# A change to a kernel

A Trainium2 kernel in Tile for eight cores. Each change is traced through the code before it is run; then its result is given, and at the end why.

## The reference

~~~python
import numpy as np
import jax
import jax.numpy as jnp
def _softmax(x, axis=-1):
    return jax.nn.softmax(x, axis=axis)
def _gelu(x):
    return jax.nn.gelu(x, approximate=True)
def _silu(x):
    return jax.nn.silu(x)
def _sigmoid(x):
    return jax.nn.sigmoid(x)
def _layernorm(x, axis=-1, eps=1e-05):
    m = jnp.mean(x, axis=axis, keepdims=True)
    v = jnp.var(x, axis=axis, keepdims=True)
    return (x - m) / jnp.sqrt(v + eps)
def _scatter_add(tgt, idx, src, axis=0):
    return tgt.at[idx].add(src)
def _segment_sum(src, seg, n):
    return jax.ops.segment_sum(src, seg, n)
kernel_name = 'mk_seq_preln_d1_jaxref_r8_8e1583'
def setup_float32(seed: int=0):
    np.random.seed(seed)
    _w = jnp.asarray
    def _L0_attn_setup():
        import jax, jax.numpy as jnp
        import numpy as np
        import math
        D_MODEL = 128
        N_HEADS = 16
        HEAD_DIM = D_MODEL // N_HEADS
        def rotary_embedding(dim, seq_len):
            inv_freq = 1.0 / 10000.0 ** (jnp.arange(0, dim, 2, dtype=jnp.float32) / dim)
            t = jnp.arange(seq_len, dtype=jnp.float32)
            freqs = t[:, None] * inv_freq[None, :]
            return jnp.concatenate((freqs, freqs), axis=-1)
        def apply_rope(x, rope):
            x1 = x[..., ::2]
            x2 = x[..., 1::2]
            ang = rope[..., ::2]
            c, s = (jnp.cos(ang), jnp.sin(ang))
            o1 = x1 * c - x2 * s
            o2 = x1 * s + x2 * c
            return jnp.stack((o1, o2), axis=-1).reshape(x.shape)
        key = jax.random.key(0)
        ks = jax.random.split(key, 9)
        d = D_MODEL
        sc = 1.0 / math.sqrt(d)
        return {'x': jax.random.normal(ks[0], (2, 256, d), dtype=jnp.float32), 'Wq': jax.random.normal(ks[1], (d, d), dtype=jnp.float32) * sc, 'bq': jax.random.normal(ks[2], (d,), dtype=jnp.float32) * 0.02, 'Wk': jax.random.normal(ks[3], (d, d), dtype=jnp.float32) * sc, 'bk': jax.random.normal(ks[4], (d,), dtype=jnp.float32) * 0.02, 'Wv': jax.random.normal(ks[5], (d, d), dtype=jnp.float32) * sc, 'bv': jax.random.normal(ks[6], (d,), dtype=jnp.float32) * 0.02, 'Wo': jax.random.normal(ks[7], (d, d), dtype=jnp.float32) * sc, 'bo': jax.random.normal(ks[8], (d,), dtype=jnp.float32) * 0.02}
    _L0_attn_in = _L0_attn_setup()
    def _L0_ffn_setup():
        import jax, jax.numpy as jnp
        import numpy as np
        D_MODEL, FF_DIM = (128, 256)
        N_SHARED, N_ROUTED, TOP_K = (1, 8, 2)
        BATCH, SEQ = (2, 256)
        key = jax.random.key(0)
        ks = jax.random.split(key, 8)
        init = lambda k, shape: jax.random.normal(k, shape, jnp.float32) * 0.02
        x = jax.random.normal(ks[0], (BATCH, SEQ, D_MODEL), jnp.float32)
        Wg = init(ks[1], (D_MODEL, N_ROUTED))
        Ws1 = init(ks[2], (D_MODEL, FF_DIM))
        Ws3 = init(ks[3], (D_MODEL, FF_DIM))
        Ws2 = init(ks[4], (FF_DIM, D_MODEL))
        We1 = init(ks[5], (N_ROUTED, D_MODEL, FF_DIM))
        We3 = init(ks[6], (N_ROUTED, D_MODEL, FF_DIM))
        We2 = init(ks[7], (N_ROUTED, FF_DIM, D_MODEL))
        return {'x': x, 'Wg': Wg, 'Ws1': Ws1, 'Ws3': Ws3, 'Ws2': Ws2, 'We1': We1, 'We3': We3, 'We2': We2}
    _L0_ffn_in = _L0_ffn_setup()
    _d = {'L0_attn_x': _L0_attn_in['x'], 'L0_attn_Wq': _L0_attn_in['Wq'], 'L0_attn_bq': _L0_attn_in['bq'], 'L0_attn_Wk': _L0_attn_in['Wk'], 'L0_attn_bk': _L0_attn_in['bk'], 'L0_attn_Wv': _L0_attn_in['Wv'], 'L0_attn_bv': _L0_attn_in['bv'], 'L0_attn_Wo': _L0_attn_in['Wo'], 'L0_attn_bo': _L0_attn_in['bo'], 'L0_ffn_Wg': _L0_ffn_in['Wg'], 'L0_ffn_Ws1': _L0_ffn_in['Ws1'], 'L0_ffn_Ws3': _L0_ffn_in['Ws3'], 'L0_ffn_Ws2': _L0_ffn_in['Ws2'], 'L0_ffn_We1': _L0_ffn_in['We1'], 'L0_ffn_We3': _L0_ffn_in['We3'], 'L0_ffn_We2': _L0_ffn_in['We2']}
    _x0 = _d['L0_attn_x']
    _d['L0_attn_x'] = jax.random.normal(jax.random.fold_in(jax.random.key(0), 1), (16, 256, 128), dtype=_x0.dtype)
    del _x0
    return _d
def reference_float32(L0_attn_x, L0_attn_Wq, L0_attn_bq, L0_attn_Wk, L0_attn_bk, L0_attn_Wv, L0_attn_bv, L0_attn_Wo, L0_attn_bo, L0_ffn_Wg, L0_ffn_Ws1, L0_ffn_Ws3, L0_ffn_Ws2, L0_ffn_We1, L0_ffn_We3, L0_ffn_We2):
    def _L0_attn_ref(x, Wq, bq, Wk, bk, Wv, bv, Wo, bo):
        import jax, jax.numpy as jnp
        import numpy as np
        import math
        D_MODEL = 128
        N_HEADS = 16
        HEAD_DIM = D_MODEL // N_HEADS
        def rotary_embedding(dim, seq_len):
            inv_freq = 1.0 / 10000.0 ** (jnp.arange(0, dim, 2, dtype=jnp.float32) / dim)
            t = jnp.arange(seq_len, dtype=jnp.float32)
            freqs = t[:, None] * inv_freq[None, :]
            return jnp.concatenate((freqs, freqs), axis=-1)
        def apply_rope(x, rope):
            x1 = x[..., ::2]
            x2 = x[..., 1::2]
            ang = rope[..., ::2]
            c, s = (jnp.cos(ang), jnp.sin(ang))
            o1 = x1 * c - x2 * s
            o2 = x1 * s + x2 * c
            return jnp.stack((o1, o2), axis=-1).reshape(x.shape)
        B, S, d = x.shape
        H, Dh = (N_HEADS, HEAD_DIM)
        q = (x @ Wq + bq).reshape(B, S, H, Dh).transpose(0, 2, 1, 3)
        k = (x @ Wk + bk).reshape(B, S, H, Dh).transpose(0, 2, 1, 3)
        v = (x @ Wv + bv).reshape(B, S, H, Dh).transpose(0, 2, 1, 3)
        rope = rotary_embedding(Dh, S)
        q = apply_rope(q, rope)
        k = apply_rope(k, rope)
        scores = jnp.einsum('bhqd,bhkd->bhqk', q, k) / math.sqrt(Dh)
        attn = jax.nn.softmax(scores, axis=-1)
        out = jnp.einsum('bhqk,bhkd->bhqd', attn, v)
        out = out.transpose(0, 2, 1, 3).reshape(B, S, d)
        return out @ Wo + bo
    def _L0_ffn_ref(x, Wg, Ws1, Ws3, Ws2, We1, We3, We2):
        import jax, jax.numpy as jnp
        import numpy as np
        D_MODEL, FF_DIM = (128, 256)
        N_SHARED, N_ROUTED, TOP_K = (1, 8, 2)
        BATCH, SEQ = (2, 256)
        B, S, d = x.shape
        E = Wg.shape[1]
        xf = x.reshape(-1, d)
        T = xf.shape[0]
        gates = jax.nn.sigmoid(xf @ Wg)
        vals, idx = jax.lax.top_k(gates, TOP_K)
        vals = vals / vals.sum(axis=-1, keepdims=True)
        w = jnp.zeros((T, E), x.dtype).at[jnp.arange(T)[:, None], idx].add(vals)
        shared = jax.nn.silu(xf @ Ws1) * (xf @ Ws3) @ Ws2
        h = jax.nn.silu(jnp.einsum('td,edf->tef', xf, We1)) * jnp.einsum('td,edf->tef', xf, We3)
        routed = jnp.einsum('tef,efd,te->td', h, We2, w)
        out = (shared + routed) / (N_SHARED + TOP_K)
        return out.reshape(B, S, d)
    x = L0_attn_x
    x = x + _L0_attn_ref(_layernorm(x, axis=-1), L0_attn_Wq, L0_attn_bq, L0_attn_Wk, L0_attn_bk, L0_attn_Wv, L0_attn_bv, L0_attn_Wo, L0_attn_bo)
    x = x + _L0_ffn_ref(_layernorm(x, axis=-1), L0_ffn_Wg, L0_ffn_Ws1, L0_ffn_Ws3, L0_ffn_Ws2, L0_ffn_We1, L0_ffn_We3, L0_ffn_We2)
    return x
_drawn_inputs = setup_float32
def setup_float32(seed=0):
    import zlib
    import numpy as np
    out = dict(_drawn_inputs(seed))
    spreads = {}
    factors = {'L0_attn_bq': 8.0,
     'L0_attn_bk': 8.0,
     'L0_attn_bo': 2.721,
     'L0_ffn_Wg': 8.0,
     'L0_ffn_Ws1': 8.0,
     'L0_ffn_Ws3': 8.0,
     'L0_ffn_Ws2': 8.0,
     'L0_ffn_We1': 8.0,
     'L0_ffn_We3': 8.0,
     'L0_ffn_We2': 8.0}
    for name, (base, spread) in spreads.items():
        noise = np.random.default_rng([zlib.crc32(name.encode()), seed]).standard_normal(out[name].shape)
        drawn = base * np.exp(spread * noise) if base else spread * noise
        out[name] = jnp.asarray(drawn.astype(out[name].dtype))
    for name, factor in factors.items():
        out[name] = (out[name] * factor).astype(out[name].dtype)
    return out
def setup_inputs():
    return {k: jnp.asarray(v).astype(jnp.bfloat16) for k, v in setup_float32(0).items()}
def reference(**inputs):
    out = reference_float32(**{k: v.astype(jnp.float32) for k, v in inputs.items()})
    return jax.tree.map(lambda v: v.astype(jnp.bfloat16), out)
~~~

## The kernel

This version passes the check below.

~~~python
import numpy as np
from concourse import mybir
BF = mybir.dt.bfloat16
HF = mybir.dt.float16
F32 = mybir.dt.float32
ACT = mybir.ActivationFunctionType
OP = mybir.AluOpType
ET = mybir.EngineType
H, DH, S, D, FF, E = 16, 8, 256, 128, 256, 8
SCALE = 1.0 / float(np.sqrt(DH))
def input_shard_spec():
    return {"L0_attn_x": (("core_a", "core_b", "hbm"), None, None)}
def _constants():
    p = np.arange(128)
    t = np.arange(2)
    pos = (2 * p[None, :] + t[:, None]).reshape(-1).astype(np.float32)
    inv = (1.0 / 10000.0 ** (np.arange(0, DH, 2, dtype=np.float32) / DH)).astype(np.float32)
    pair = (p % 8) // 2
    freq = np.where(pair % 2 == 0, inv[0], inv[2]).astype(np.float32)
    ang = freq[:, None] * pos[None, :]
    sign = np.where(p % 2 == 0, -1.0, 1.0).astype(np.float32)
    mask = np.zeros((128, 4), np.float32)
    mask[p, (p % 32) // 8] = 1.0
    return np.concatenate([np.eye(128, dtype=np.float32), mask, np.cos(ang), np.sin(ang) * sign[:, None]],
                          axis=1).astype(np.float16)
def kernel(tc, ins, outs):
    nc = tc.nc
    V, A, G, T, SP = nc.vector, nc.scalar, nc.gpsimd, nc.tensor, nc.sync
    x = ins["L0_attn_x"]
    out = outs[0]
    cb_d = nc.inline_tensor(_constants(), name="cb_tab")
    with tc.sbuf_pool(name="const", bufs=1) as cp, tc.sbuf_pool(name="work", bufs=2) as wp, \
            tc.psum_pool(name="pM", bufs=2) as pM, tc.psum_pool(name="pA", bufs=1) as pA, \
            tc.manual_schedule(engines={ET.PE, ET.Activation, ET.DVE, ET.Pool, ET.SP}):
        xs = cp.tile([128, 2, 2, 128], BF, name="xs")
        cb = cp.tile([128, 132], HF, name="cb")
        rope = cp.tile([128, 2, 256], HF, name="rope")
        W = {n: cp.tile([128, 128], BF, name="W" + n) for n in "qkvo"}
        brow = cp.tile([128, 4, 128], BF, name="brow")
        Wg = cp.tile([128, 8], BF, name="Wg")
        W1 = cp.tile([128, 9, 256], BF, name="W1")
        W3 = cp.tile([128, 9, 256], BF, name="W3")
        W2 = cp.tile([128, 9, 2, 128], BF, name="W2")
        def ldx(s):
            SP.dma_start(out=xs[:, s], in_=x[s, :, :].rearrange("(p t) d -> p t d", t=2))
        def ldw(n):
            SP.dma_start(out=W[n][:], in_=ins["L0_attn_W" + n][:, :])
        ldx(0)
        SP.dma_start(out=cb[:], in_=cb_d[:, 0:132])
        ldw("k")
        ldw("q")
        SP.dma_start(out=rope[:].rearrange("p a b -> p (a b)"), in_=cb_d[:, 132:644])
        ldw("v")
        ldx(1)
        ldw("o")
        SP.dma_start(out=Wg[:], in_=ins["L0_ffn_Wg"][:, :])
        SP.dma_start(out=W1[:, 8], in_=ins["L0_ffn_Ws1"][:, :])
        SP.dma_start(out=W3[:, 8], in_=ins["L0_ffn_Ws3"][:, :])
        SP.dma_start(out=W2[:, 8], in_=ins["L0_ffn_Ws2"][:, :].rearrange("(p c) d -> p c d", c=2))
        for h in range(2):
            es = slice(4 * h, 4 * h + 4)
            SP.dma_start(out=W1[:, es], in_=ins["L0_ffn_We1"][es].rearrange("e d f -> d e f"))
            SP.dma_start(out=W3[:, es], in_=ins["L0_ffn_We3"][es].rearrange("e d f -> d e f"))
            SP.dma_start(out=W2[:, es], in_=ins["L0_ffn_We2"][es].rearrange("e (p c) d -> p e c d", c=2))
        ident = cb[:, 0:128]
        warm = cp.tile([128, 128], BF, name="warm")
        tiny = cp.tile([128, 4], F32, name="tiny")
        V.memset(warm[:], 0.0)
        V.memset(tiny[:], 1.0)
        eps = cp.tile([128, 1], F32, name="eps")
        V.memset(eps[:], 1e-5)
        V.memset(brow[:], 0.0)
        A.activation(tiny[:, 2:3], tiny[:, 0:1], ACT.Sqrt)
        for i, n in enumerate("kqvo"):
            G.dma_start(out=brow[0:1, i], in_=ins["L0_attn_b" + n][:].unsqueeze(0))
        ones = cp.tile([128, 256], HF, name="ones")
        G.memset(ones[:], 1.0)
        mhalf = cp.tile([128, 2], F32, name="mhalf")
        G.memset(mhalf[:], -0.5)
        mask = cp.tile([128, 4, 256], HF, name="mask")
        Wsw = {n: cp.tile([128, 128], BF, name="Wsw" + n) for n in "kq"}
        bsw = cp.tile([128, 2, 128], BF, name="bsw")
        G.memset(bsw[:], 0.0)
        def swaps(n, i):
            d2 = Wsw[n][:].rearrange("p (a b) -> p a b", b=2)
            s2 = W[n][:].rearrange("p (a b) -> p a b", b=2)
            bd = bsw[0:1, i].rearrange("p (a b) -> p a b", b=2)
            bs = brow[0:1, i].rearrange("p (a b) -> p a b", b=2)
            for b in range(2):
                G.tensor_copy(d2[:, :, b], s2[:, :, 1 - b])
            for b in range(2):
                G.tensor_copy(bd[:, :, b], bs[:, :, 1 - b])
        swaps("k", 0)
        swaps("q", 1)
        G.tensor_copy(mask[:], cb[:, 128:132].unsqueeze(2).to_broadcast([128, 4, 256]))
        va = cp.tile([128, 2, 2, 16, 9], HF, name="va")
        G.memset(va[:, :, :, :, 8], 1.0)
        gt = [cp.tile([128, 2, 16], F32, name="gt%d" % s) for s in range(2)]
        rp = [cp.tile([128, 2, 8], F32, name="rp%d" % s) for s in range(2)]
        for s in range(2):
            for i in range(8):
                G.memset(gt[s][:, :, 8 + i:9 + i], -1.0 - i)
                if i < 6:
                    G.memset(rp[s][:, :, 2 + i:3 + i], -1.0 - i)
        def pm(name="pm"):
            return pM.tile([128, 512], F32, name="pm")
        warm4 = warm[:].unsqueeze(1).to_broadcast([128, 4, 128])
        wps = pm()
        for _ in range(6):
            T.matmul(wps[:], warm[:], warm4, start=True, stop=True)
        xn = [cp.tile([128, 2, 128], HF, name="xn%d" % s) for s in range(2)]
        xnT = [cp.tile([128, 256], HF, name="xnT%d" % s) for s in range(2)]
        rot = {n: [cp.tile([128, 256], HF, name="rot%s%d" % (n, s)) for s in range(2)] for n in "kq"}
        qm = [cp.tile([128, 4, 256], HF, name="qm%d" % s) for s in range(2)]
        mv1 = [cp.tile([128, 2, 2], F32, name="mv1%d" % s) for s in range(2)]
        rs1 = [cp.tile([128, 2], F32, name="rs1%d" % s) for s in range(2)]
        def stats1(s):
            mv, rs = mv1[s], rs1[s]
            st = wp.tile([128, 2, 6], F32, name="st1")
            for t in range(2):
                V.bn_stats(st[:, t], xs[:, s, t])
            for t in range(2):
                V.bn_aggr(mv[:, t], st[:, t])
            if s == 0:
                sd = wp.tile([128, 2], F32, name="sd")
                A.activation(sd[:], mv[:, :, 1], ACT.Sqrt, bias=eps[:])
                A.activation(tiny[:, 3:4], tiny[:, 0:1], ACT.Exp)
                V.reciprocal(rs[:], sd[:])
            else:
                ve = wp.tile([128, 2], F32, name="ve")
                V.tensor_scalar(ve[:], mv[:, :, 1], 1e-5, None, OP.add)
                G.tensor_tensor(rs[:], ve[:], mhalf[:], OP.pow)
        def norm1(s):
            for t in range(2):
                V.tensor_scalar(xn[s][:, t], xs[:, s, t], mv1[s][:, t, 0:1], rs1[s][:, t:t + 1], OP.subtract, OP.mult)
        def trans(src, dst, eng=None):
            p = pm()
            pb = p[:].bitcast(HF)
            for t in range(2):
                T.transpose(pb[:, t * 128:(t + 1) * 128], src(t), ident)
            if eng is A:
                A.copy(dst[:], pb[:, 0:256])
            else:
                V.tensor_copy(dst[:], pb[:, 0:256])
        def xT(s):
            trans(lambda t: xn[s][:, t], xnT[s])
        pp = {}
        def proj_b(n, s):
            i = "kq".index(n)
            p = pp[n, s] = pm()
            T.matmul(p[:, 0:256], brow[:, i], ones[:], start=True, stop=False, skip_group_check=True)
            T.matmul(p[:, 256:512], bsw[:, i], ones[:], start=False, stop=False, skip_group_check=True)
        def proj_w(n, s):
            p = pp[n, s]
            T.matmul(p[:, 0:256], W[n][:], xnT[s][:], start=False, stop=True, skip_group_check=True)
            T.matmul(p[:, 256:512], Wsw[n][:], xnT[s][:], start=False, stop=True, skip_group_check=True)
        rr = {}
        def ropem(n, s, a, b):
            if (n, s) not in rr:
                rr[n, s] = wp.tile([128, 2, 256], HF, name="r")
            r = rr[n, s]
            pv_ = pp[n, s][:].rearrange("p (h c) -> p h c", h=2)
            V.tensor_tensor(r[:, :, a:b], pv_[:, :, a:b], rope[:, :, a:b], OP.mult)
        def ropea(n, s, a, b):
            r = rr[n, s]
            V.tensor_tensor(rot[n][s][:, a:b], r[:, 0, a:b], r[:, 1, a:b], OP.add)
        def qmask(s, jp):
            V.tensor_tensor(qm[s][:, 2 * jp:2 * jp + 2],
                            rot["q"][s][:].unsqueeze(1).to_broadcast([128, 2, 256]),
                            mask[:, 2 * jp:2 * jp + 2], OP.mult)
        def vproj(s, eng=None):
            p = pm()
            for t in range(2):
                o = p[:, t * 128:(t + 1) * 128]
                T.matmul(o, ones[:, 0:128], brow[:, 2], start=(t == 0), stop=False, skip_group_check=True)
                T.matmul(o, xnT[s][:, t * 128:(t + 1) * 128], W["v"][:], start=False, stop=True,
                         skip_group_check=True)
            (A.copy if eng is A else V.tensor_copy)(
                va[:, s, :, :, 0:8], p[:, 0:256].rearrange("p (t h e) -> p t h e", t=2, h=16))
        oT = [cp.tile([128, 256], HF, name="oT%d" % s) for s in range(2)]
        xn2T = [cp.tile([128, 256], HF, name="xn2T%d" % s) for s in range(2)]
        xw = [cp.tile([128, 9, 256], BF, name="xw%d" % s) for s in range(2)]
        o_ = [cp.tile([128, 2, 16, 8], HF, name="o%d" % s) for s in range(2)]
        xn2 = [cp.tile([128, 2, 128], HF, name="xn2%d" % s) for s in range(2)]
        w = [cp.tile([128, 2, 8], HF, name="w%d" % s) for s in range(2)]
        wT = [cp.tile([16, 128], HF, name="wT%d" % s) for s in range(2)]
        wd = [nc.dram_tensor("wd%d" % s, [16, 128], HF) for s in range(2)]
        wB = [cp.tile([128, 2, 8, 128], HF, name="wB%d" % s) for s in range(2)]
        outsb = cp.tile([128, 2, 2, 128], BF, name="outsb")
        every = [cp.tile([128, 8, n], BF, name="every%d" % i) for i, n in enumerate((256, 128, 128))]
        acc = [pA.tile([128, 512], F32, name="acc%d" % s) for s in range(2)]
        pv = [acc[s][:, 0:288].rearrange("p (t h e) -> p t h e", t=2, h=16) for s in range(2)]
        st2 = {}
        def resid(p, s, t, first, stop):
            T.matmul(p, ident, xs[:, s, t], start=first, stop=False, skip_group_check=True)
            T.matmul(p, ones[:, 0:128], brow[:, 3], start=False, stop=False, skip_group_check=True)
            T.matmul(p, oT[s][:, t * 128:(t + 1) * 128], W["o"][:], start=False, stop=stop, skip_group_check=True)
        def m_rec(s):
            rc = wp.tile([128, 2, 16], F32, name="rc")
            V.reciprocal(rc[:], pv[s][:, :, :, 8])
            st2["rc", s] = rc
        def m_norm(s):
            rc = st2["rc", s]
            V.tensor_tensor(o_[s][:], pv[s][:, :, :, 0:8], rc[:].unsqueeze(3).to_broadcast([128, 2, 16, 8]),
                            OP.mult)
        def m_oT(s, eng=None):
            trans(lambda t: o_[s][:, t].rearrange("p h e -> p (h e)"), oT[s], eng)
        def m_wo(s):
            p = pm()
            for t in range(2):
                resid(p[:, t * 128:(t + 1) * 128], s, t, t == 0, True)
            st2["p", s] = p
        def m_stats(s):
            p = st2["p", s]
            mv = wp.tile([128, 2, 2], F32, name="mv2")
            st = wp.tile([128, 2, 6], F32, name="st2")
            for t in range(2):
                V.bn_stats(st[:, t], p[:, t * 128:(t + 1) * 128])
            for t in range(2):
                V.bn_aggr(mv[:, t], st[:, t])
            ve = wp.tile([128, 2], F32, name="ve")
            V.tensor_scalar(ve[:], mv[:, :, 1], 1e-5, None, OP.add)
            rs = wp.tile([128, 2], F32, name="rs2")
            G.tensor_tensor(rs[:], ve[:], mhalf[:], OP.pow)
            st2["mv", s] = (mv, rs)
        def m_xn2(s):
            p = st2["p", s]
            mv, rs = st2["mv", s]
            for t in range(2):
                V.tensor_scalar(xn2[s][:, t], p[:, t * 128:(t + 1) * 128], mv[:, t, 0:1], rs[:, t:t + 1],
                                OP.subtract, OP.mult)
        def m_x2T(s, eng=None):
            trans(lambda t: xn2[s][:, t], xn2T[s], eng)
            G.tensor_scalar(xw[s][:, 8], xn2T[s][:], 1.0 / 3.0, None, OP.mult)
        def m_gate(s):
            pg = pm()
            for t in range(2):
                T.matmul(pg[:, t * 8:(t + 1) * 8], xn2T[s][:, t * 128:(t + 1) * 128], Wg[:],
                         start=(t == 0), stop=True, skip_group_check=True)
            st2["g", s] = pg
        def m_top2(s):
            pg = st2["g", s]
            g8 = gt[s][:, :, 0:8]
            if s == 0:
                eg = wp.tile([128, 16], F32, name="eg")
                A.activation(eg[:], pg[:, 0:16], ACT.Exp, scale=-1.0)
                e1 = wp.tile([128, 16], F32, name="e1")
                V.tensor_scalar(e1[:], eg[:], 1.0, None, OP.add)
                V.reciprocal(g8, e1[:].rearrange("p (t e) -> p t e", t=2))
            else:
                z0 = wp.tile([128, 16], F32, name="z0")
                V.tensor_scalar(z0[:], pg[:, 0:16], 1e-20, None, OP.is_lt)
                z = wp.tile([128, 16], F32, name="eg")
                V.scalar_tensor_tensor(z[:], pg[:, 0:16], -1e-20, z0[:], OP.is_gt, OP.mult)
                x1 = wp.tile([128, 16], F32, name="e1")
                V.scalar_tensor_tensor(x1[:], z[:], 2e-20, pg[:, 0:16], OP.mult, OP.add)
                sg = wp.tile([128, 16], F32, name="sg")
                A.activation(sg[:], x1[:], ACT.Silu)
                rx = wp.tile([128, 16], F32, name="rx")
                V.reciprocal(rx[:], x1[:])
                V.tensor_tensor(g8, sg[:].rearrange("p (t e) -> p t e", t=2),
                                rx[:].rearrange("p (t e) -> p t e", t=2), OP.mult)
            m8 = wp.tile([128, 2, 8], F32, name="m8")
            for t in range(2):
                V.max(m8[:, t], gt[s][:, t, 0:8])
            V.tensor_copy(rp[s][:, :, 0:2], m8[:, :, 0:2])
            den = wp.tile([128, 2], F32, name="den")
            V.tensor_tensor(den[:], m8[:, :, 0], m8[:, :, 1], OP.add)
            rep = wp.tile([128, 2, 16], F32, name="rep")
            for t in range(2):
                V.match_replace(rep[:, t], rp[s][:, t], gt[s][:, t], 0.0)
            d3 = wp.tile([128, 2], F32, name="d3")
            V.tensor_scalar(d3[:], den[:], 3.0, None, OP.mult)
            df = wp.tile([128, 2, 8], F32, name="df")
            V.tensor_tensor(df[:], g8, rep[:, :, 0:8], OP.subtract)
            rd = wp.tile([128, 2], F32, name="rd")
            V.reciprocal(rd[:], d3[:])
            V.tensor_tensor(w[s][:], df[:], rd[:].unsqueeze(2).to_broadcast([128, 2, 8]), OP.mult)
        def m_wT(s):
            p = pm()
            pb = p[:].bitcast(HF)
            T.transpose(pb[0:16, 0:128], w[s][:].rearrange("p t e -> p (t e)"), ident)
            A.copy(wT[s][:], pb[0:16, 0:128])
            SP.dma_start(out=wd[s][:, :], in_=wT[s][:])
            SP.dma_start(out=wB[s][:].rearrange("p t e n -> p (t e n)"),
                         in_=wd[s][:, :].flatten().unsqueeze(0).to_broadcast([128, 2048]))
        def x_pool(s, e0, e1, eng):
            for t in range(2):
                eng.tensor_tensor(xw[s][:, e0:e1, t * 128:(t + 1) * 128], wB[s][:, t, e0:e1],
                                  xn2T[s][:, t * 128:(t + 1) * 128].unsqueeze(1).to_broadcast([128, e1 - e0, 128]),
                                  OP.mult)
        def m_xw(s, ep):
            pw = pM.tile([128, 2, 256], F32, name="pm")
            for ei in range(2):
                for t in range(2):
                    e = 2 * ep + ei
                    T.matmul(pw[:, ei, t * 128:(t + 1) * 128], w[s][:, t, e:e + 1].to_broadcast([128, 128]),
                             ident, start=True, stop=True, skip_group_check=True)
            V.tensor_tensor(xw[s][:, 2 * ep:2 * ep + 2], pw[:],
                            xn2T[s][:].unsqueeze(1).to_broadcast([128, 2, 256]), OP.mult)
        stats1(0)
        norm1(0)
        proj_b("k", 0)
        xT(0)
        proj_w("k", 0)
        ropem("k", 0, 0, 128)
        proj_b("q", 0)
        proj_w("q", 0)
        ropea("k", 0, 0, 128)
        ropem("q", 0, 0, 256)
        ropea("q", 0, 0, 256)
        qmask(0, 0)
        ropem("k", 0, 128, 256)
        ropea("k", 0, 128, 256)
        qmask(0, 1)
        vproj(0, A)
        units = [(s, gp, jp, kt) for s in range(2) for jp in range(2) for kt in range(2) for gp in range(2)]
        with tc.psum_pool(name="pS", bufs=2) as pS:
            ps_ = {}
            pe_ = {}
            def score(i):
                s, gp, jp, kt = units[i]
                ps = pS.tile([128, 2, 2, 256], F32, name="ps")
                for gi in range(2):
                    g = 2 * gp + gi
                    T.matmul(ps[:, gi], rot["k"][s][32 * g:32 * g + 32, kt * 128:(kt + 1) * 128],
                             qm[s][32 * g:32 * g + 32, 2 * jp:2 * jp + 2, :],
                             start=True, stop=True, tile_position=(32 * g, 0))
                ps_[i] = ps
            def expo(i):
                pe = wp.tile([128, 2, 2, 256], BF, name="pe", bufs=3)
                A.activation(pe[:], ps_[i][:], ACT.Exp, scale=SCALE)
                pe_[i] = pe
            def pvmm(i):
                s, gp, jp, kt = units[i]
                for gi in range(2):
                    for ji in range(2):
                        h = 4 * (2 * gp + gi) + 2 * jp + ji
                        for qt in range(2):
                            T.matmul(pv[s][:, qt, h], pe_[i][:, gi, ji, qt * 128:(qt + 1) * 128],
                                     va[:, s, kt, h], start=(i % 8 == 0 and gi + ji + qt == 0),
                                     stop=(kt == 1), skip_group_check=True)
            def filler(i, n=2):
                s = units[i][0]
                for _ in range(n):
                    T.matmul(acc[s][:, 288:512].rearrange("p (a b) -> p a b", b=112), warm[:],
                             warm[:, 0:112].unsqueeze(1).to_broadcast([128, 2, 112]),
                             start=False, stop=True, skip_group_check=True)
            F2 = lambda i: (lambda: filler(i, 2))
            extra = {
                0: [lambda: stats1(1), lambda: norm1(1)],
                1: [F2(0)],
                2: [F2(1), lambda: xT(1)],
                3: [lambda: proj_b("k", 1), lambda: proj_w("k", 1), lambda: ropem("k", 1, 0, 256),
                    lambda: ropea("k", 1, 0, 256)],
                4: [lambda: proj_b("q", 1), lambda: proj_w("q", 1), lambda: ropem("q", 1, 0, 256),
                    lambda: ropea("q", 1, 0, 256), lambda: qmask(1, 0), lambda: qmask(1, 1)],
                5: [lambda: vproj(1)],
                6: [F2(5)],
                7: [F2(6)],
                8: [lambda: m_rec(0), lambda: m_norm(0)],
                9: [F2(8), lambda: m_oT(0)],
                10: [lambda: m_wo(0), lambda: m_stats(0)],
                11: [F2(10), lambda: m_xn2(0)],
                12: [F2(11), lambda: m_x2T(0)],
                13: [F2(12), lambda: m_gate(0), lambda: m_top2(0)],
                14: [F2(13)],
                15: [F2(14), lambda: m_wT(0), lambda: m_xw(0, 0), lambda: m_xw(0, 1)],
            }
            score(0)
            score(1)
            for i in range(16):
                expo(i)
                if i + 2 < 16:
                    score(i + 2)
                if i > 0:
                    pvmm(i - 1)
                for f in extra.get(i, ()):
                    f()
            pvmm(15)
        A.activation(tiny[:, 2:3], tiny[:, 0:1], ACT.Silu)
        order = [(0, 0, 256, (e,)) for e in (8, 0, 1, 2, 3, 4, 5, 6, 7)]
        for t in range(2):
            order += [(1, t * 128, 128, es) for es in ((8, 0), (1, 2), (3, 4), (5, 6), (7,))]
        NU = len(order)
        y_ = {}
        h1_, h3_, h_ = {}, {}, {}
        with tc.psum_pool(name="pH", bufs=2) as pH:
            def fill(i, Wt, src, name):
                s, n0, nt, es = order[i]
                p = pH.tile([128, 512], F32, name=name)
                v = p[:, 0:len(es) * 2 * nt].rearrange("p (e c n) -> p e c n", e=len(es), c=2)
                for ei, e in enumerate(es):
                    for c in range(2):
                        T.matmul(v[:, ei, c], Wt[:, e].rearrange("p (m c) -> p c m", c=2)[:, c],
                                 src(s, e)[:, n0:n0 + nt], start=True, stop=True, skip_group_check=True)
                return p
            def fill1(i):
                h1_[i] = fill(i, W1, lambda s, e: xn2T[s], "h1")
            def fill3(i):
                h3_[i] = fill(i, W3, lambda s, e: xw[s][:, e], "h3")
            def act(i):
                s, n0, nt, es = order[i]
                n = len(es) * 2 * nt
                sl = wp.tile([128, 512], BF, name="sl", bufs=3)
                A.activation(sl[:, 0:n], h1_[i][:, 0:n], ACT.Silu)
                h = wp.tile([128, 512], BF, name="h", bufs=3)
                V.tensor_tensor(h[:, 0:n], h3_[i][:, 0:n], sl[:, 0:n], OP.mult)
                h_[i] = h[:, 0:n].rearrange("p (e c n) -> p e c n", e=len(es), c=2)
            def ymm(i):
                s, n0, nt, es = order[i]
                if es[0] == 8 and n0 == 0:
                    y_[s] = pA.tile([128, 2, 128], F32, name="acc%d" % s)
                for t in range(nt // 128):
                    tt = n0 // 128 + t
                    if es[0] == 8:
                        resid(y_[s][:, tt], s, tt, tt == 0, False)
                    for ei, e in enumerate(es):
                        for c in range(2):
                            T.matmul(y_[s][:, tt], h_[i][:, ei, c, t * 128:(t + 1) * 128], W2[:, e, c],
                                     start=False, stop=(e == 7 and c == 1), skip_group_check=True)
            def send(k):
                s, t0, nt = ((0, 0, 2), (1, 0, 1), (1, 1, 1))[k]
                V.tensor_copy(outsb[:, s, t0:t0 + nt], y_[s][:, t0:t0 + nt])
                with tc.collective(replica_groups=[list(range(8))], shared_outs=[every[k][:]], sems=1) as cc:
                    (recv,) = cc.sems
                    inc = cc.remote_dma_broadcast_einops(
                        every[k][:], outsb[:, s, t0:t0 + nt].rearrange("p t d -> p (t d)"), remote_sem=recv,
                        repeat="R p f -> S p R f")
                    cc.wait_inc(recv, inc, acquire=[every[k][:]])
                o = out[:, :, :].rearrange("(r s) (p t) d -> s p r t d", s=2, t=2)[s]
                SP.dma_start(out=o[:, :, t0:t0 + nt], in_=every[k][:].rearrange("p r (t d) -> p r t d", t=nt))
            extra2 = {
                0: [lambda: m_rec(1), lambda: m_norm(1)],
                1: [lambda: m_oT(1, A)],
                2: [lambda: m_wo(1), lambda: m_stats(1)],
                3: [lambda: x_pool(0, 4, 6, G), lambda: m_xn2(1)],
                4: [lambda: m_x2T(1, A), lambda: x_pool(0, 6, 8, G)],
                5: [lambda: m_gate(1), lambda: m_top2(1)],
                6: [lambda: m_xw(1, 0)],
                7: [lambda: m_xw(1, 1)],
                9: [lambda: m_xw(1, 2), lambda: send(0)],
                10: [lambda: m_xw(1, 3)],
                14: [lambda: send(1)],
            }
            fill1(0)
            fill3(0)
            for i in range(NU):
                act(i)
                if i + 1 < NU:
                    fill1(i + 1)
                    fill3(i + 1)
                if i > 0:
                    ymm(i - 1)
                for f in extra2.get(i, ()):
                    f()
            ymm(NU - 1)
            send(2)
~~~

## The check

Each version is built for the chip and then run in the instruction-level simulator with its race detector on. The run must end, and the outputs must be finite and agree with the reference within bounds. A version can fail by a data race, a semaphore race, a deadlock, NaN or inf, wrong values, a read of memory that it has not written, or a refusal by the build. The simulator fills memory that was never written with NaN and refuses most reads of bytes that still belong to an earlier tile. Tile gives a tile its slot at its first write; tiles of one tag take their slots in the order in which the code first writes them, while other ready work may be reordered; a deadlock over slots is found when the kernel is built.

## Change 1, to the kernel above

~~~diff
--- before.py
+++ after.py
@@ -52,7 +52,9 @@
         SP.dma_start(out=rope[:].rearrange("p a b -> p (a b)"), in_=cb_d[:, 132:644])
         ldw("v")
         ldx(1)
+        SP.dma_start(out=brow[0:1, 2], in_=ins["L0_attn_bv"][:].unsqueeze(0))
         ldw("o")
+        SP.dma_start(out=brow[0:1, 3], in_=ins["L0_attn_bo"][:].unsqueeze(0))
         SP.dma_start(out=Wg[:], in_=ins["L0_ffn_Wg"][:, :])
         SP.dma_start(out=W1[:, 8], in_=ins["L0_ffn_Ws1"][:, :])
         SP.dma_start(out=W3[:, 8], in_=ins["L0_ffn_Ws3"][:, :])
@@ -65,36 +67,35 @@
         ident = cb[:, 0:128]
         warm = cp.tile([128, 128], BF, name="warm")
         tiny = cp.tile([128, 4], F32, name="tiny")
-        V.memset(warm[:], 0.0)
-        V.memset(tiny[:], 1.0)
         eps = cp.tile([128, 1], F32, name="eps")
-        V.memset(eps[:], 1e-5)
-        V.memset(brow[:], 0.0)
-        A.activation(tiny[:, 2:3], tiny[:, 0:1], ACT.Sqrt)
-        for i, n in enumerate("kqvo"):
-            G.dma_start(out=brow[0:1, i], in_=ins["L0_attn_b" + n][:].unsqueeze(0))
         ones = cp.tile([128, 256], HF, name="ones")
-        G.memset(ones[:], 1.0)
         mhalf = cp.tile([128, 2], F32, name="mhalf")
-        G.memset(mhalf[:], -0.5)
+        va = cp.tile([128, 2, 2, 16, 9], HF, name="va")
         mask = cp.tile([128, 4, 256], HF, name="mask")
         Wsw = {n: cp.tile([128, 128], BF, name="Wsw" + n) for n in "kq"}
         bsw = cp.tile([128, 2, 128], BF, name="bsw")
-        G.memset(bsw[:], 0.0)
-        def swaps(n, i):
+        for i, n in enumerate("kq"):
+            G.dma_start(out=brow[0:1, i], in_=ins["L0_attn_b" + n][:].unsqueeze(0))
+        V.memset(warm[:], 0.0)
+        V.memset(tiny[:], 1.0)
+        V.memset(eps[:], 1e-5)
+        V.memset(brow[:], 0.0)
+        V.memset(bsw[:], 0.0)
+        V.memset(ones[:], 1.0)
+        V.memset(mhalf[:], -0.5)
+        V.memset(va[:, :, :, :, 8], 1.0)
+        A.activation(tiny[:, 2:3], tiny[:, 0:1], ACT.Sqrt)
+        def swap_w(n, eng):
             d2 = Wsw[n][:].rearrange("p (a b) -> p a b", b=2)
             s2 = W[n][:].rearrange("p (a b) -> p a b", b=2)
-            bd = bsw[0:1, i].rearrange("p (a b) -> p a b", b=2)
-            bs = brow[0:1, i].rearrange("p (a b) -> p a b", b=2)
             for b in range(2):
-                G.tensor_copy(d2[:, :, b], s2[:, :, 1 - b])
-            for b in range(2):
-                G.tensor_copy(bd[:, :, b], bs[:, :, 1 - b])
-        swaps("k", 0)
-        swaps("q", 1)
+                eng.tensor_copy(d2[:, :, b], s2[:, :, 1 - b])
+        bd = bsw[0:1].rearrange("p i (a b) -> p i a b", b=2)
+        bs = brow[0:1, 0:2].rearrange("p i (a b) -> p i a b", b=2)
+        for b in range(2):
+            G.tensor_copy(bd[:, :, :, b], bs[:, :, :, 1 - b])
+        swap_w("k", G)
         G.tensor_copy(mask[:], cb[:, 128:132].unsqueeze(2).to_broadcast([128, 4, 256]))
-        va = cp.tile([128, 2, 2, 16, 9], HF, name="va")
-        G.memset(va[:, :, :, :, 8], 1.0)
         gt = [cp.tile([128, 2, 16], F32, name="gt%d" % s) for s in range(2)]
         rp = [cp.tile([128, 2, 8], F32, name="rp%d" % s) for s in range(2)]
         for s in range(2):
@@ -106,8 +107,11 @@
             return pM.tile([128, 512], F32, name="pm")
         warm4 = warm[:].unsqueeze(1).to_broadcast([128, 4, 128])
         wps = pm()
-        for _ in range(6):
-            T.matmul(wps[:], warm[:], warm4, start=True, stop=True)
+        def warmup(n):
+            for _ in range(n):
+                T.matmul(wps[:], warm[:], warm4, start=True, stop=True)
+        warmup(6)
+        acc = [pA.tile([128, 512], F32, name="acc%d" % s) for s in range(2)]
         xn = [cp.tile([128, 2, 128], HF, name="xn%d" % s) for s in range(2)]
         xnT = [cp.tile([128, 256], HF, name="xnT%d" % s) for s in range(2)]
         rot = {n: [cp.tile([128, 256], HF, name="rot%s%d" % (n, s)) for s in range(2)] for n in "kq"}
@@ -147,7 +151,7 @@
         pp = {}
         def proj_b(n, s):
             i = "kq".index(n)
-            p = pp[n, s] = pm()
+            p = pp[n, s] = pm() if s else acc[1 - i]
             T.matmul(p[:, 0:256], brow[:, i], ones[:], start=True, stop=False, skip_group_check=True)
             T.matmul(p[:, 256:512], bsw[:, i], ones[:], start=False, stop=False, skip_group_check=True)
         def proj_w(n, s):
@@ -188,7 +192,6 @@
         wB = [cp.tile([128, 2, 8, 128], HF, name="wB%d" % s) for s in range(2)]
         outsb = cp.tile([128, 2, 2, 128], BF, name="outsb")
         every = [cp.tile([128, 8, n], BF, name="every%d" % i) for i, n in enumerate((256, 128, 128))]
-        acc = [pA.tile([128, 512], F32, name="acc%d" % s) for s in range(2)]
         pv = [acc[s][:, 0:288].rearrange("p (t h e) -> p t h e", t=2, h=16) for s in range(2)]
         st2 = {}
         def resid(p, s, t, first, stop):
@@ -301,11 +304,13 @@
         stats1(0)
         norm1(0)
         proj_b("k", 0)
+        proj_b("q", 0)
         xT(0)
+        swap_w("q", V)
+        warmup(1)
         proj_w("k", 0)
+        proj_w("q", 0)
         ropem("k", 0, 0, 128)
-        proj_b("q", 0)
-        proj_w("q", 0)
         ropea("k", 0, 0, 128)
         ropem("q", 0, 0, 256)
         ropea("q", 0, 0, 256)
@@ -314,6 +319,7 @@
         ropea("k", 0, 128, 256)
         qmask(0, 1)
         vproj(0, A)
+        warmup(6)
         units = [(s, gp, jp, kt) for s in range(2) for jp in range(2) for kt in range(2) for gp in range(2)]
         with tc.psum_pool(name="pS", bufs=2) as pS:
             ps_ = {}
@@ -340,13 +346,13 @@
                             T.matmul(pv[s][:, qt, h], pe_[i][:, gi, ji, qt * 128:(qt + 1) * 128],
                                      va[:, s, kt, h], start=(i % 8 == 0 and gi + ji + qt == 0),
                                      stop=(kt == 1), skip_group_check=True)
-            def filler(i, n=2):
+            def filler(i, n=3):
                 s = units[i][0]
                 for _ in range(n):
                     T.matmul(acc[s][:, 288:512].rearrange("p (a b) -> p a b", b=112), warm[:],
                              warm[:, 0:112].unsqueeze(1).to_broadcast([128, 2, 112]),
                              start=False, stop=True, skip_group_check=True)
-            F2 = lambda i: (lambda: filler(i, 2))
+            F2 = lambda i: (lambda: filler(i, 3))
             extra = {
                 0: [lambda: stats1(1), lambda: norm1(1)],
                 1: [F2(0)],
@@ -363,9 +369,9 @@
                 10: [lambda: m_wo(0), lambda: m_stats(0)],
                 11: [F2(10), lambda: m_xn2(0)],
                 12: [F2(11), lambda: m_x2T(0)],
-                13: [F2(12), lambda: m_gate(0), lambda: m_top2(0)],
+                13: [F2(12), lambda: m_gate(0)],
                 14: [F2(13)],
-                15: [F2(14), lambda: m_wT(0), lambda: m_xw(0, 0), lambda: m_xw(0, 1)],
+                15: [F2(14), lambda: m_top2(0)],
             }
             score(0)
             score(1)
@@ -431,7 +437,7 @@
                 o = out[:, :, :].rearrange("(r s) (p t) d -> s p r t d", s=2, t=2)[s]
                 SP.dma_start(out=o[:, :, t0:t0 + nt], in_=every[k][:].rearrange("p r (t d) -> p r t d", t=nt))
             extra2 = {
-                0: [lambda: m_rec(1), lambda: m_norm(1)],
+                0: [lambda: m_rec(1), lambda: m_norm(1), lambda: m_xw(0, 1)],
                 1: [lambda: m_oT(1, A)],
                 2: [lambda: m_wo(1), lambda: m_stats(1)],
                 3: [lambda: x_pool(0, 4, 6, G), lambda: m_xn2(1)],
@@ -445,6 +451,8 @@
             }
             fill1(0)
             fill3(0)
+            m_wT(0)
+            m_xw(0, 0)
             for i in range(NU):
                 act(i)
                 if i + 1 < NU:
~~~

### Trace

1. Hunks in order.
- SP gains two DMAs, into `brow[0:1, 2]` and `brow[0:1, 3]`, at the weight loads.
- The constants block moves the tile calls up. G's DMAs of `brow` rows 0 and 1 now stand ahead of the memsets. The memsets of `bsw`, `ones`, `mhalf` and `va` go from G to V. `swaps` is split into two joint bias copies and `swap_w`.
- `warmup(n)` keeps `wps` (tag `pm`) alive; `acc` is created earlier.
- `proj_b` for `s == 0` uses `acc[1 - i]` in place of a `pm` tile.
- The start sequence is reordered, with `swap_w("q", V)`, `warmup(1)` and `warmup(6)`.
- Fillers go from 2 to 3 matmuls.
- `m_top2(0)`, `m_wT(0)`, `m_xw(0, 0)` and `m_xw(0, 1)` move later.

2. Who writes `brow`, and in what order? In the code before the change the order is `V.memset(brow[:], 0.0)`, then four G DMAs into partition 0. After it, the order is `SP.dma_start(out=brow[0:1, 2], ...)`, the same for index 3, `G.dma_start(out=brow[0:1, i], ...)` for i = 0 and 1, and only then `V.memset(brow[:], 0.0)`. The tile is `[128, 4, 128]`, so the memset covers partition 0 and all four rows. No later line writes `brow`.

3. Could the memset run ahead of the DMAs? Tile records write-after-write dependencies in the order in which the code issues the accesses. The memset comes last, so it waits for all four DMAs to complete and then clears their bytes. That leaves every byte of `brow` zero on every schedule. It is an ordered overwrite, so there is no race in it, and every byte read later has been written.

4. Who reads the zeros? The copy `G.tensor_copy(bd[:, :, :, b], bs[:, :, :, 1 - b])` follows the memset, so `bsw[0:1]` becomes zero too. `proj_b` multiplies `brow[:, i]` and `bsw[:, i]` by ones: q and k get no bias. `vproj` reads `brow[:, 2]` and `resid` reads `brow[:, 3]`: both add zero. The kernel computes the block with bq, bk, bv and bo all missing.

5. Is the loss large enough to count? `factors` scales bq and bk to about 0.16 and bo to about 0.054; bv stays at 0.02. The residual x has spread near 1, so leaving out bo shifts the input of the second layernorm by about five percent. The FFN weights are scaled by 8 to about 0.16, so a projection over 128 inputs has spread near 1.8, and the FFN output over 256 hidden values is several times x. A five percent change in its input gives errors of some tenths, and a token near a tie in the top-2 gate takes another expert. The check's bounds are left out; errors of this size lie well above bfloat16 rounding.

6. Does `wps` deadlock the `pm` slots? `pM` has two slots. `wps` takes one and stays live until `warmup(6)` after `vproj(0, A)`. `xT(0)` takes the other. The four projection halves of s = 0 now sit in `acc`, so the next `pm` tile is that of `vproj(0, A)`. Allocation draws on a free pool, and the slot of `xT(0)` is free after `V.tensor_copy(dst[:], pb[:, 0:256])`. The next `pm` after that is `xT(1)`, behind the last warmup on PE. No cycle appears.

7. Does `acc` carry two uses safely? k goes to `acc[1]`, q to `acc[0]`, one 2 KiB bank each. `proj_b` writes columns 0 to 255 with `start=True`, then 256 to 511 without; the PSUM page of the Trainium skill has the first clear the whole bank's bits, so the second overwrites and `proj_w` accumulates. `pvmm(0)` reopens `acc[0]` with `start=True` after `ropem("q", 0, 0, 256)` has read it, an order Tile tracks. `pvmm(8)` does the same for `acc[1]`. The third filler matmul only adds zero in columns 288 to 511.

8. Are the moved operands legal and written in time? The V memsets are all to SBUF. `swap_w("q", V)` reads `W["q"]`, loaded by SP, and writes `Wsw["q"]` before `proj_w("q", 0)`. `va[..., 8]` is written before any `pvmm`.

9. Is `xw[0]` ready for each `fill3`? `fill3(0)` uses e = 8, written by `m_x2T(0)` at unit 12. `fill3(1)` uses e = 0, from `m_xw(0, 0)` ahead of the loop. `fill3(3)` at i = 2 uses e = 2, from `m_xw(0, 1)` at i = 0. `fill3(5)` at i = 4 uses e = 4, from `x_pool(0, 4, 6, G)` at i = 3. `fill3(7)` at i = 6 uses e = 6, from i = 4. `wB` is loaded by `m_wT(0)` before the loop. The gate's `pm` tile is held from unit 13 to unit 15, with no other `pm` in between.

10. PSUM space: `pM` 2 banks, `pA` 2, then `pS` 4 or `pH` 4, which makes 8 in either phase, as many as there are.

11. Weighing. The only fault found is the memset of `brow` that now follows all its loads. It is certain on every schedule, is ordered, and yields finite numbers without any of the four biases. The slot life of `wps` was the other risk, closed by the free slot of `xT(0)`. The forecast is that the run ends and the outputs differ from the reference by more than the bounds.

Verdict before the run: it gives wrong values (chance of passing: 4 in 100).

### Result

The version gave wrong values.

~~~text
AssertionError: relative error 1.473197e-01 > 2e-2
assert 0.14731966381439252 < 0.02
~~~

## Trying a fix

Step 3 of the trace found this fault: `V.memset(brow[:], 0.0)` after all four bias DMAs. The message's relative error 1.473197e-01, against the bound 2e-2, fits four missing biases. The repair must clear `brow` before its first load, the SP one of row 2.

~~~diff
--- before.py
+++ after.py
@@ -38,4 +38,5 @@
         W = {n: cp.tile([128, 128], BF, name="W" + n) for n in "qkvo"}
         brow = cp.tile([128, 4, 128], BF, name="brow")
+        V.memset(brow[:], 0.0)
         Wg = cp.tile([128, 8], BF, name="Wg")
         W1 = cp.tile([128, 9, 256], BF, name="W1")
@@ -80,5 +81,4 @@
         V.memset(tiny[:], 1.0)
         V.memset(eps[:], 1e-5)
-        V.memset(brow[:], 0.0)
         V.memset(bsw[:], 0.0)
         V.memset(ones[:], 1.0)
~~~

The memset now comes first in program order, so both SP loads and both G loads wait for it and their bytes survive. Partitions 1 to 127 stay zero, and the `bsw` copies read real biases after the memset of `bsw`. No tile or slot is added. The SP loads gain a wait on V, whose memset waits for nothing, so no cycle arises. A second numeric fault hidden by the first remains a small risk. Chance of passing: 95 in 100.

The patched version passed the check.

The pass confirms that the order of the clear and the loads of `brow` was the fault, and that nothing else in the change breaks the check; the patched version was not run on a chip. The patch cures the fault by moving one memset. It gives up the freedom of the four bias loads, and of what stands behind them on the SP and G queues, to start before V has cleared `brow`. The early loads on SP and G, the held `wps` and the projections in `acc` stay.

## Why change 1 failed

The rule comes from the code: where memsets and loads cover the same bytes, a reader gets the last one that stands before it in program order. Before the change, the memset of `brow` stood ahead of all four G loads, and that order protected the biases. A chip executing the failing program would lose the biases too, since the order is built into it (not run).

The trace in hindsight. The forecast of the trace was right. Steps 2 and 3 decided it: the memset is last in order over all four rows, and the overwrite is ordered. Step 4 follows the zeros to every reader, and step 5 judged the size with the bounds left out. The patched version keeps the held `wps` slot, the projections in `acc`, the later `m_top2(0)` and the three-matmul fillers, so its pass supports steps 6 to 10 for the simulator. Which bias carries how much of the error was not run.

To carry over. When memsets and loads of one tile are reordered or moved to other queues, list every write to those bytes in code order and check that the clear still precedes each load. Ordered writes raise no race, so a clear that comes after the loads but before every reader shows only in the values.
